# A change to a kernel

A Trainium2 kernel in raw Bass. Each change is traced through the code before it is run; then its result is given, and at the end why.

## The inputs

From the reference program:

~~~python
kernel_name = 'mk_early_fusion_d1_tok_img768_r4_a2e494'
~~~

The reference program's inputs, by name, type and shape:

~~~text
x: float32 [64, 1, 96, 96]
txt: float32 [64, 128, 192]
L0_tok_W: float32 [192, 256]
L0_attn_ln_g: float32 [192]
L0_attn_ln_b: float32 [192]
L0_attn_W_qkv: float32 [192, 576]
L0_attn_b_qkv: float32 [576]
L0_attn_qn_g: float32 [16]
L0_attn_qn_b: float32 [16]
L0_attn_kn_g: float32 [16]
L0_attn_kn_b: float32 [16]
L0_attn_W_proj: float32 [192, 192]
L0_attn_b_proj: float32 [192]
L0_ffn_gumbel_weights: float32 [3]
L0_ffn_n1l_g: float32 [192]
L0_ffn_n1l_b: float32 [192]
L0_ffn_n1s_g: float32 [192]
L0_ffn_n1s_b: float32 [192]
L0_ffn_w_qkv: float32 [192, 576]
L0_ffn_w_proj: float32 [192, 192]
L0_ffn_b_proj: float32 [192]
L0_ffn_n2l_g: float32 [192]
L0_ffn_n2l_b: float32 [192]
L0_ffn_n2s_g: float32 [192]
L0_ffn_n2s_b: float32 [192]
L0_ffn_w_fc1: float32 [192, 768]
L0_ffn_b_fc1: float32 [768]
L0_ffn_w_fc2: float32 [768, 192]
L0_ffn_b_fc2: float32 [192]
~~~

## The kernel

This version passes the check below. Parts that the changes do not touch are left out, as marked.

~~~python
from contextlib import ExitStack
import concourse.bass as bass
from concourse import mybir
F32 = mybir.dt.float32
F16 = mybir.dt.float16
ALU = mybir.AluOpType
ACT = mybir.ActivationFunctionType
AX_X = mybir.AxisListType.X
BATCH = 64
IMG = 36
TXT = 128
SEQ = IMG + TXT
D = 192
H = 12
HD = D // H
PK = 256
HID = 4 * D
EPS = 1e-5
PAIRS = BATCH // 2
LARGE = PAIRS // 2
KEEP = (D, D // 2, D // 3)
P = 128
C = 3
IMG_AT = (0, 64)
IMG_END = 64 + IMG
KT = D // 2
LO = D - P
BLK = 64
NPT = H // 2
HG = 3
NHG = H // HG
TILES = C * NHG
WS = 64.0
SCALE = HD ** -0.5
LOW_ROW = 32
NHT = HID // P
def heads_of(g):
    h = 2 * HG * (g // 2) + g % 2
    return slice(h, h + 2 * HG - 1, 2)
def at(n, per, k):
    if isinstance(n, int):
        return n * per + k
    j, off = n
    return j * (2 * per) + (off * per + k)
def later(n, k):
    return not isinstance(n, int) or n >= k
def build(nc, a):
    ctx = ExitStack()
    with ctx:
        def sb(name, shape, dt=F32):
            return ctx.enter_context(nc.sbuf_tensor(name, shape, dt))
        def sem(name):
            return ctx.enter_context(nc.semaphore(name))
        def sems(name):
            return [sem(f"{name}{i}") for i in range(2)]
        h1_dram = nc.dram_tensor("h1_scratch", [PAIRS, P, C * D], F32, kind="Internal").ap()
        x2_dram = nc.dram_tensor("x2_scratch", [PAIRS, P, C * D], F32, kind="Internal").ap()
        bank = [ctx.enter_context(nc.psum_tensor(f"bank{i}", [P, 512], F32)) for i in range(8)]
        SM = [bank[0], bank[1]]
        SE = [bank[2], bank[3]]
        TP = [bank[4], bank[5]]
        G0, G1 = bank[6], bank[7]
        QK_BANK = (G0, G1, G0)
        V_BANK = ((G1, 0), (G1, D), (G0, 0))
        O_BANK = (SE[0], SE[1], SE[0])
        Y_BANK = ((SE[1], 0), (SE[1], D), (SE[0], 0))
        def half(b):
            return b[:, :].bitcast(F16)
        def item(b):
            return half(TP[b])[:, 0:NPT * SEQ].rearrange("p (t s) -> p t s", t=NPT)
        idf = sb("idf", [P, P])
        idh = sb("idh", [P, P], F16)
# ... lines 73 to 107 left out
        ks = sb("ks", [P, C * H, BLK], F16)
        qT = [sb(f"qT{i}", [P, NPT, 2 * SEQ], F16) for i in range(2)]
        kT = [sb(f"kT{i}", [P, NPT, 2 * SEQ], F16) for i in range(2)]
        v1 = [sb(f"v1_{i}", [P, C, H, 32]) for i in range(2)]
        negmax = sb("negmax", [P, C, H])
        probs = sb("probs", [P, C, H, SEQ])
        oT = sb("oT", [P, 3, C, P])
        rden = sb("rden", [P, C, H])
# ... lines 116 to 149 left out
        s_qhi, s_khi, s_qlo, s_klo, s_mz = sem("q_hi"), sem("k_hi"), sem("q_lo"), sem("k_lo"), sem("shift_cleared")
        s_ktpe, s_kt, s_qtpe, s_qt = sem("k_transposed"), sem("kT_ready"), sem("q_transposed"), sem("qT_ready")
        s_sc, s_mx = sem("scores_for_max"), sem("max_taken")
        s_mh, s_ml = sem("max_hi"), sem("max_lo")
        s_qmpe, s_qm = sem("shifted_q_transposed"), sem("shifted_qT_ready")
# ... lines 155 to 167 left out
        UNITS = 2 * PAIRS
        def kind(n):
            if not 0 <= n < UNITS:
                return None
            return "A" if n < PAIRS else "L" if n < PAIRS + LARGE else "S"
        def run_steps(eng, step):
            n = -2
            while n <= UNITS:
                kinds = [kind(n + i) for i in (-1, 0, 1, 2)]
                end = n
                while [kind(end + i) for i in (-1, 0, 1, 2)] == kinds:
                    end += 1
                pairs = (end - n) // 2
                if n < 2 or n % 2 or pairs < 2:
                    step(n, n % 2, *kinds)
                    n += 1
                else:
                    with eng.Fori(n // 2, n // 2 + pairs) as j:
                        for u in range(2):
                            step((j, u), u, *kinds)
                    n += 2 * pairs
        def plus(n, k):
            return n + k if isinstance(n, int) else (n[0], n[1] + k)
        def pair_of(n, k):
            base = 0 if k == "A" else PAIRS
            return n - base if isinstance(n, int) else n[0] * 2 + (n[1] - base)
        def run_mlp(eng, mstep):
            for lo, hi, k in ((0, LARGE, "L"), (LARGE, PAIRS, "S")):
                n = lo
                for _ in range(2):
                    mstep(n, n % 2, k, k)
                    n += 1
                with eng.Fori(n // 2, (hi - 2) // 2) as j:
                    for u in range(2):
                        mstep((j, u), u, k, k)
                mstep(hi - 2, 0, k, k)
                mstep(hi - 1, 1, k, "S" if hi < PAIRS else None)
        def at_parity(n, per):
            return per * (n // 2 + 1) if isinstance(n, int) else n[0] * per + per * (n[1] // 2 + 1)
        def hin_count(n):
            return 16 * (n // 2 + 1 - PAIRS // 2) if isinstance(n, int) else \
                n[0] * 16 + 16 * (n[1] // 2 + 1 - PAIRS // 2)
        def resx_count(n):
            return at(n, C, C - C * PAIRS)
        def mlp_at(m, k, per, c):
            return at(m, per, c) if k == "L" else at(m, 3 * per, c - 2 * per * LARGE)
        def branch_parity(m, k, br):
            off = m if isinstance(m, int) else m[1]
            return (off if k == "L" else off + br) % 2
        @block.sync
        def _(sp):
            n_w = 0
            def load(dst, src):
                sp.dma_start(dst, src).then_inc(s_w, 16)
            def load_rows(dst, src):
                load(dst[:, 0, :], src[0:P, :])
                load(dst[0:LO, 1, :], src[P:D, :])
                load(dst[LO:P, 1, :], src[P:D, :])
# ... lines 226 to 245 left out
            def index(p):
                return p if isinstance(p, int) else sp.snap(p)
# ... lines 248 to 260 left out
            def store_unit(n, u, k):
                p = index(pair_of(n, k))
                sp.wait_ge(s_y, at(n, C, C))
                dst = h1_dram if k == "A" else x2_dram
                sp.dma_start(dst[bass.ds(p, 1), :, :].rearrange("o p f -> p (o f)"),
                             outb[u][:, :, :].rearrange("p c d -> p (c d)")).then_inc(s_stored[u], 16)
            def step(n, u, ko, kb, kf, kp):
                if kp:
                    load_unit(plus(n, 2), u, kp)
                if ko:
                    store_unit(plus(n, -1), 1 - u, ko)
            sp.wait_ge(s_zero, 1)
            run_steps(sp, step)
            for u in range(2):
                sp.wait_ge(s_stored[u], 16 * PAIRS)
            def mload(m, u):
                p = index(m if isinstance(m, int) else m[0] * 2 + m[1])
                for dst, src, s in ((x2in, x2_dram, s_mx2), (h1in, h1_dram, s_mh1)):
                    sp.dma_start(dst[u][:, :, :].rearrange("p c d -> p (c d)"),
                                 src[bass.ds(p, 1), :, :].rearrange("o p f -> p (o f)")).then_inc(s[u], 16)
            def mstep(m, u, kb, kf):
                if kf:
                    mload(plus(m, 1), 1 - u)
                p = index(m if isinstance(m, int) else m[0] * 2 + m[1])
                sp.wait_ge(m_y, at(m, 3, 3))
                both = a["out"].rearrange("(q b) s d -> q b s d", b=2)[bass.ds(p, 1), :, :, :]\
                    .rearrange("q b s d -> (q b) s d")
                sp.dma_start(both[:, IMG:SEQ, :].rearrange("b t d -> t b d"), outb[u][:, 0:2, :])\
                    .then_inc(s_out[u], 16)
                for b in range(2):
                    sp.dma_start(both[b:b + 1, 0:IMG, :].rearrange("b t d -> t (b d)"),
                                 outb[u][IMG_AT[b]:IMG_AT[b] + IMG, 2, :]).then_inc(s_out[u], 16)
# ... lines 293 to 297 left out
        def _(pool):
# ... lines 299 to 322 left out
            def power(n):
                pool.wait_ge(s_ve, at(n, 2, 2))
                nc.gpsimd.tensor_tensor(rstd[:, :, :], ve[:, :, :],
                                        neghalf[:, 0:2 * C].rearrange("p (a c) -> p a c", a=2),
                                        ALU.pow).then_inc(s_rstd, 1)
            def residual(n, u, k):
                pool.wait_ge(s_xn, at(n, C, C))
                if k == "A":
                    pool.wait_ge(s_tokin[u], at_parity(n, 32))
                    pool.wait_ge(s_toksb, at(n, 1, 1))
                else:
                    pool.wait_ge(s_resx, resx_count(n))
                if later(n, 2):
                    pool.wait_ge(s_y, at(plus(n, -2), C, C))
                nc.gpsimd.tensor_tensor(resb[u][:, :, :], (hin if k == "A" else resx)[u][:, :, :],
                                        b_prj[k][:, :].unsqueeze(1).to_broadcast([P, C, D]),
                                        ALU.add).then_inc(s_resb, 1)
            def gain(n, k):
                if k != "A":
                    return
                pool.wait_ge(s_sq, at(n, 1, 1))
                nc.gpsimd.tensor_tensor(qk[:, :, :, :], qk[:, :, :, :],
                                        gains[:, :, :].unsqueeze(2).to_broadcast([P, 2, C, D]),
                                        ALU.mult).then_inc(s_qkg, 1)
            def lows(n, src, dst, s_hi, s_lo):
                pool.wait_ge(s_hi, at(n, 1, 1))
                nc.gpsimd.tensor_tensor(dst[:, :, D:2 * P], src[:, :, P:D], dst[:, :, P:D],
                                        ALU.subtract).then_inc(s_lo, 1)
                nc.gpsimd.tensor_tensor(dst[:, :, 2 * P:3 * P], src[:, :, 0:P], dst[:, :, 0:P],
                                        ALU.subtract).then_inc(s_lo, 1)
            def clear_shift(n):
                if later(n, 1):
                    pool.wait_ge(s_qmpe, at(plus(n, -1), 2, 2))
                zero = zeros[:, 0:1].unsqueeze(2).to_broadcast([P, C * H, 2])
                nc.gpsimd.tensor_tensor(qs[:, :, 2 * HD:2 * HD + 2], zero, zero, ALU.add).then_inc(s_mz, 1)
            def step(n, u, ko, kb, kf, kp):
                if kf:
                    gain(plus(n, 1), kf)
                if ko:
                    lows(plus(n, -1), on, os_, s_ohi, s_olo)
                if kf:
                    residual(plus(n, 1), 1 - u, kf)
                    clear_shift(plus(n, 1))
                if kp:
                    power(plus(n, 2))
                    lows(plus(n, 2), xn, xs, s_xhi, s_xlo)
            pool.wait_ge(s_wv, SETUP_STEPS)
            run_steps(pool, step)
            def mfront(m, u):
                pool.wait_ge(m_ve, at(m, 1, 1))
                nc.gpsimd.tensor_tensor(rstd[:, 0, :], ve[:, 0, :], neghalf[:, 0:C], ALU.pow).then_inc(m_rstd, 1)
            def mres(m, u, k):
                for s in (s_mx2, s_mh1):
                    pool.wait_ge(s[u], at_parity(m, 16))
                if later(m, 2):
                    pool.wait_ge(m_y, at(plus(m, -2), 3, 3))
                nc.gpsimd.tensor_tensor(resb[u][:, :, :], x2in[u][:, :, :], h1in[u][:, :, :],
                                        ALU.add).then_inc(m_r1, 1)
                pool.wait_ge(m_r1, at(m, 1, 1))
                nc.gpsimd.tensor_tensor(resb[u][:, :, :], resb[u][:, :, :],
                                        b_fc2[k][:, :].unsqueeze(1).to_broadcast([P, C, D]),
                                        ALU.add).then_inc(m_res, 1)
            def mstep(m, u, kb, kf):
                if kf:
                    mfront(plus(m, 1), 1 - u)
                mres(m, u, kb)
            mfront(0, 0)
            run_mlp(pool, mstep)
        @block.scalar
        def _(act):
            def tok_copy(n, u, k):
                if k != "A":
                    return
                act.wait_ge(s_tokmm, at(n, 1, 1))
                if later(n, 2):
                    act.wait_ge(s_xn, at(plus(n, -2), C, C))
                    act.wait_ge(s_resb, at(plus(n, -2), 1, 1))
                nc.scalar.activation(hin[u][0:IMG_END, 2, :], G1[0:IMG_END, 0:D], ACT.Copy).then_inc(s_toksb, 1)
            def x_high(n):
                act.wait_ge(s_xn, at(n, C, C))
                if later(n, 1):
                    act.wait_ge(s_xtpe, at(plus(n, -1), 2, 2))
                nc.scalar.activation(xs[:, :, 0:D], xn[:, :, :], ACT.Copy).then_inc(s_xhi, 1)
            def rows_copy(n, dst, s_pe, s_done, i):
                c0, cn = ((0, 2), (2, 1))[i]
                if dst is xt and i == 0 and later(n, 1):
                    act.wait_ge(s_vmm, at(plus(n, -1), 2, 2))
                act.wait_ge(s_pe, at(n, 2, i + 1))
                nc.scalar.activation(dst[:, c0:c0 + cn, :, :].rearrange("p c t n -> p (c t n)"),
                                     half(TP[i])[:, 0:3 * cn * P], ACT.Copy).then_inc(s_done, 1)
            def qk_copy(n, c):
                act.wait_ge(s_qkmm, at(n, C, c + 1))
                if c == 0 and later(n, 1):
                    act.wait_ge(s_qlo, at(plus(n, -1), 1, 1))
                nc.scalar.activation(qk[:, :, c, :],
                                     QK_BANK[c][:, 0:2 * D].rearrange("p (a d) -> p a d", a=2),
                                     ACT.Copy, scale=1.0 / WS).then_inc(s_qk, 1)
            def v_copy(n, u, chunks):
                c0, cn = chunks[0], len(chunks)
                bk, o = V_BANK[c0]
                act.wait_ge(s_vmm, at(n, 2, 1 if c0 < 2 else 2))
                if c0 == 0 and later(n, 2):
                    act.wait_ge(s_otpe, at(plus(n, -2), 2, 2))
                nc.scalar.activation(v1[u][:, c0:c0 + cn, :, 0:HD],
                                     bk[:, o:o + cn * D].rearrange("p (c h d) -> p c h d", c=cn, h=H),
                                     ACT.Copy, scale=1.0 / WS).then_inc(s_v, 1)
            def qk_square(n, k):
                if k != "A":
                    return
                act.wait_ge(s_qk, at(n, C, C))
                nc.scalar.activation(sq[:, :, :, :], qk[:, :, :, :], ACT.Square).then_inc(s_sq, 1)
            def head_power(n, k):
                if k != "A":
                    return
                act.wait_ge(s_hve, at(n, 1, 1))
                nc.scalar.activation(hrstd[:, :], hvar[:, :], ACT.Ln).then_inc(s_hln, 1)
                act.wait_ge(s_hln, at(n, 1, 1))
                nc.scalar.activation(hrstd[:, :], hrstd[:, :], ACT.Exp, scale=-0.5).then_inc(s_hrstd, 1)
            def k_high(n, k):
                if k == "A":
                    act.wait_ge(s_qkb, at(n, 1, 1))
                else:
                    act.wait_ge(s_qk, at(n, C, C))
                if later(n, 1):
                    act.wait_ge(s_ktpe, at(plus(n, -1), 2, 2))
                src = qk[:, 1, :, :].rearrange("p c (h d) -> p (c h) d", h=H).unsqueeze(2)
                nc.scalar.activation(ks[:, :, 0:2 * HD].rearrange("p g (r d) -> p g r d", r=2),
                                     src.to_broadcast([P, C * H, 2, HD]), ACT.Copy).then_inc(s_khi, 1)
            def q_high(n):
                if later(n, 1):
                    act.wait_ge(s_qmpe, at(plus(n, -1), 2, 2))
                src = qk[:, 0, :, :].rearrange("p c (h d) -> p (c h) d", h=H).unsqueeze(2)
                dst = qs[:, :, :].rearrange("p g (r d) -> p g r d", d=HD)[:, :, 0:4:3, :]
                nc.scalar.activation(dst, src.to_broadcast([P, C * H, 2, HD]), ACT.Copy,
                                     scale=SCALE).then_inc(s_qhi, 1)
            def heads_copy(n, dst, s_pe, s_done):
                act.wait_ge(s_pe, at(n, 2, 2))
                nc.scalar.activation(dst[:, :, SEQ:2 * SEQ], item(1), ACT.Copy).then_inc(s_done, 1)
            def exps(n, tiles):
                for t in tiles:
                    c, g = divmod(t, NHG)
                    rows = P if c < 2 else IMG_END
                    act.wait_ge(s_st, at(n, TILES, t + 1))
                    if t == 0 and later(n, 1):
                        act.wait_ge(s_otpe, at(plus(n, -1), 2, 2))
                    nc.scalar.activation(probs[0:rows, c, heads_of(g), :],
                                         SE[t % 2][0:rows, 0:HG * SEQ].rearrange("p (h s) -> p h s", h=HG),
                                         ACT.Exp).then_inc(s_ex, 1)
            def o_copy(n):
                for b in range(2):
                    act.wait_ge(s_otpe, at(n, 2, b + 1))
                    if b == 0 and later(n, 1):
                        act.wait_ge(s_onpe, at(plus(n, -1), C, C))
                    o = SM[b][:, 0:3 * SEQ].rearrange("p (g s) -> p g s", g=3)
                    nc.scalar.activation(oT[:, :, b, :], o[:, :, 0:TXT], ACT.Copy).then_inc(s_ot, 1)
                    nc.scalar.activation(oT[:, :, 2, IMG_AT[b]:IMG_AT[b] + IMG], o[:, :, TXT:SEQ],
                                         ACT.Copy).then_inc(s_ot, 1)
            def o_high(n):
                act.wait_ge(s_on, at(n, C, C))
                if later(n, 1):
                    act.wait_ge(s_oupe, at(plus(n, -1), 2, 2))
                nc.scalar.activation(os_[:, :, 0:D], on[:, :, :], ACT.Copy).then_inc(s_ohi, 1)
            def step(n, u, ko, kb, kf, kp):
                prev, nx, n2, v = plus(n, -1), plus(n, 1), plus(n, 2), 1 - u
                if kf:
                    qk_copy(nx, 0)
                    qk_copy(nx, 1)
                    qk_copy(nx, 2)
                    qk_square(nx, kf)
                if kp:
                    tok_copy(n2, u, kp)
                if ko:
                    o_high(prev)
                if kf:
                    head_power(nx, kf)
                if ko:
                    rows_copy(prev, ou, s_oupe, s_ou, 0)
                    rows_copy(prev, ou, s_oupe, s_ou, 1)
                if kf:
                    v_copy(nx, v, (0, 1))
                    v_copy(nx, v, (2,))
                if kb:
                    heads_copy(n, qT[u], s_qmpe, s_qm)
                if kf:
                    k_high(nx, kf)
                if kb:
                    exps(n, range(0, 6))
                if kf:
                    q_high(nx)
                if kb:
                    exps(n, range(6, 8))
                if kf:
                    heads_copy(nx, kT[v], s_ktpe, s_kt)
                if kb:
                    exps(n, range(8, 10))
                if kp:
                    x_high(n2)
                if kb:
                    exps(n, range(10, TILES))
                if kf:
                    heads_copy(nx, qT[v], s_qtpe, s_qt)
                if kb:
                    o_copy(n)
                if kp:
                    rows_copy(n2, xt, s_xtpe, s_xt, 0)
                    rows_copy(n2, xt, s_xtpe, s_xt, 1)
            act.wait_ge(s_wv, SETUP_STEPS)
            run_steps(act, step)
            def mfront(m, u):
                act.wait_ge(m_xn, at(m, C, C))
                if later(m, 1):
                    act.wait_ge(m_tpe, at(plus(m, -1), 2, 2))
                nc.scalar.activation(xs[:, :, 0:D], xn[:, :, :], ACT.Copy).then_inc(m_hi, 1)
            def gelus(m, k, branch, row):
                for t in range(NHT):
                    act.wait_ge(m_f1, mlp_at(m, k, NHT, NHT * branch + t + 1))
                    if t == 0:
                        if later(m, 1) or branch >= 2:
                            act.wait_ge(m_f2, mlp_at(m, k, 3, 3 * (branch - 1)))
                    nc.scalar.activation(gT[branch_parity(m, k, branch)][:, t, :],
                                         bank[t % 3][:, 0:C * P], ACT.Gelu,
                                         bias=b_fc1[:, row, t:t + 1], scale=1.0 / WS).then_inc(m_g, 1)
            def mstep(m, u, kb, kf):
                for br, row in enumerate((0,) if kb == "L" else (1, 2, 3)):
                    gelus(m, kb, br, row)
                    if br == 0 and kf:
                        mfront(plus(m, 1), 1 - u)
            mfront(0, 0)
            run_mlp(act, mstep)
        @block.vector
        def _(dve):
            steps = [0]
            def link(ins):
                ins.then_inc(s_wv, 1)
                steps[0] += 1
                dve.wait_ge(s_wv, steps[0])
            V = nc.vector
            link(V.memset(both_rows[:, :], 0.0))
# ... lines 561 to 564 left out
            def split(dst, raw):
                link(V.tensor_copy(dst[:, 0, :], raw[:, 0, :]))
                link(V.tensor_copy(dst[:, 2, :], raw[:, 1, :]))
                link(V.tensor_tensor(dst[:, 1, :], raw[:, 0, :], dst[:, 0, :], ALU.subtract))
                link(V.memset(dst[LO:P, 3, :], 0.0))
                link(V.tensor_tensor(dst[0:LO, 3, :], raw[0:LO, 1, :], dst[0:LO, 2, :], ALU.subtract))
            def center(t, lanes):
                v = t.rearrange("p (g d) -> p g d", d=HD)
                link(V.tensor_reduce(out=gmean[:, lanes, :], in_=v, op=ALU.add, axis=AX_X))
                link(V.tensor_scalar(gmean[:, lanes, :], gmean[:, lanes, :], 1.0 / HD, None, ALU.mult))
                link(V.tensor_tensor(v, v, gmean[:, lanes, :].unsqueeze(2).to_broadcast([P, 24, HD]),
                                     ALU.subtract))
# ... lines 577 to 636 left out
            def norm_stats(n, h, s_st, s_ag, s_v, lanes):
                for c in range(C):
                    V.bn_stats(out=stats[:, c, :], in_=h[:, c, :]).then_inc(s_st, 1)
                dve.wait_ge(s_st, at(n, C, C))
                V.memset(carrier[:, :], 0.0)
                for c in range(C):
                    V.bn_aggr(out=mv[:, c, :], in_=stats[:, c, :]).then_inc(s_ag, 1)
                dve.wait_ge(s_ag, at(n, C, C))
                for lane, (mul, add) in enumerate(lanes):
                    V.tensor_scalar(ve[:, lane, :], mv[:, :, 1], mul, add, ALU.mult, ALU.add).then_inc(s_v, 1)
            def lows(n, src, dst, s_hi, s_lo):
                dve.wait_ge(s_hi, at(n, 1, 1))
                V.tensor_tensor(dst[:, :, D:2 * P], src[:, :, P:D], dst[:, :, P:D],
                                ALU.subtract).then_inc(s_lo, 1)
                V.tensor_tensor(dst[:, :, 2 * P:3 * P], src[:, :, 0:P], dst[:, :, 0:P],
                                ALU.subtract).then_inc(s_lo, 1)
            def x_stats(n, u, k):
                if k == "A":
                    dve.wait_ge(s_tokin[u], at_parity(n, 32))
                    dve.wait_ge(s_toksb, at(n, 1, 1))
                else:
                    dve.wait_ge(s_hin[u], hin_count(n))
                norm_stats(n, hin[u], s_stats, s_aggr, s_ve, ((1.0 + EPS, EPS * EPS), (1.0, EPS)))
# ... lines 660 to 672 left out
            def head_variance(n, k):
                if k != "A":
                    return
                dve.wait_ge(s_sq, at(n, 1, 1))
                V.tensor_reduce(out=hvar[:, :], in_=sq[:, :, :, :].rearrange("p a c (h d) -> p (a c h) d", h=H),
                                op=ALU.add, axis=AX_X).then_inc(s_hvar, 1)
                dve.wait_ge(s_hvar, at(n, 1, 1))
                V.tensor_scalar(hvar[:, :], hvar[:, :], 1.0 / HD, EPS, ALU.mult, ALU.add).then_inc(s_hve, 1)
            def head_norm(n, k):
                if k != "A":
                    return
                heads = qk[:, :, :, :].rearrange("p a c (h d) -> p (a c h) d", h=H)
                dve.wait_ge(s_hrstd, at(n, 1, 1))
                V.scalar_tensor_tensor(out=newton[:, :], in0=hrstd[:, :], scalar=-0.5, in1=hrstd[:, :],
                                       op0=ALU.mult, op1=ALU.mult).then_inc(s_newton, 1)
                dve.wait_ge(s_newton, at(n, 3, 1))
                V.tensor_tensor(newton[:, :], newton[:, :], hvar[:, :], ALU.mult).then_inc(s_newton, 1)
                dve.wait_ge(s_newton, at(n, 3, 2))
                V.scalar_tensor_tensor(out=hrstd[:, :], in0=newton[:, :], scalar=1.5, in1=hrstd[:, :],
                                       op0=ALU.add, op1=ALU.mult).then_inc(s_newton, 1)
                dve.wait_ge(s_newton, at(n, 3, 3))
                dve.wait_ge(s_qkg, at(n, 1, 1))
                V.tensor_tensor(heads, heads, hrstd[:, :].unsqueeze(2).to_broadcast([P, 72, HD]),
                                ALU.mult).then_inc(s_qkn, 1)
                dve.wait_ge(s_qkn, at(n, 1, 1))
                V.tensor_tensor(qk[:, :, :, :], qk[:, :, :, :],
                                shifts[:, :, :].unsqueeze(2).to_broadcast([P, 2, C, D]),
                                ALU.add).then_inc(s_qkb, 1)
            def k_low(n):
                dve.wait_ge(s_khi, at(n, 1, 1))
                V.tensor_tensor(ks[:, :, 3 * HD:4 * HD],
                                qk[:, 1, :, :].rearrange("p c (h d) -> p (c h) d", h=H), ks[:, :, 0:HD],
                                ALU.subtract).then_inc(s_klo, 1)
            def q_low(n):
                dve.wait_ge(s_qhi, at(n, 1, 1))
                V.scalar_tensor_tensor(out=qs[:, :, HD:2 * HD],
                                       in0=qk[:, 0, :, :].rearrange("p c (h d) -> p (c h) d", h=H),
                                       scalar=SCALE, in1=qs[:, :, 0:HD], op0=ALU.mult,
                                       op1=ALU.subtract).then_inc(s_qlo, 1)
            def heads_copy(n, dst, s_pe, s_done):
                dve.wait_ge(s_pe, at(n, 2, 1))
                V.tensor_copy(dst[:, :, 0:SEQ], item(0)).then_inc(s_done, 1)
            def maxes(n, tiles):
                for t in tiles:
                    c, g = divmod(t, NHG)
                    rows = P if c < 2 else IMG_END
                    dve.wait_ge(s_sc, at(n, TILES, t + 1))
                    V.tensor_reduce(out=negmax[0:rows, c, heads_of(g)],
                                    in_=SM[t % 2][0:rows, 0:HG * SEQ].rearrange("p (h s) -> p h s", h=HG),
                                    op=ALU.max, axis=AX_X, negate=True).then_inc(s_mx, 1)
            def shift(n):
                dve.wait_ge(s_mx, at(n, TILES, TILES))
                nm = negmax[:, :, :].rearrange("p c h -> p (c h)")
                V.tensor_copy(qs[:, :, 2 * HD], nm).then_inc(s_mh, 1)
                dve.wait_ge(s_mh, at(n, 1, 1))
                V.tensor_tensor(qs[:, :, 2 * HD + 1], nm, qs[:, :, 2 * HD], ALU.subtract).then_inc(s_ml, 1)
            def o_norm(n, c):
                o = O_BANK[c][:, 0:3 * P].rearrange("p (h e) -> p h e", h=H)
                dve.wait_ge(s_onpe, at(n, C, c + 1))
                V.reciprocal(rden[:, c, :], o[:, :, HD]).then_inc(s_rden, 1)
                dve.wait_ge(s_rden, at(n, C, c + 1))
                if c == 0 and later(n, 1):
                    dve.wait_ge(s_ohi, at(plus(n, -1), 1, 1))
                V.tensor_tensor(on[:, c, :].rearrange("p (h d) -> p h d", h=H), o[:, :, 0:HD],
                                rden[:, c, :].unsqueeze(2).to_broadcast([P, H, HD]),
                                ALU.mult).then_inc(s_on, 1)
            def adds(n, u):
                dve.wait_ge(s_resb, at(n, 1, 1))
                if later(n, 2):
                    dve.wait_ge(s_stored[u], at_parity(plus(n, -2), 16))
                for c in range(C):
                    bk, o = Y_BANK[c]
                    dve.wait_ge(s_ype, at(n, 2, 1 if c < 2 else 2))
                    V.scalar_tensor_tensor(out=outb[u][:, c, :], in0=bk[:, o:o + D], scalar=1.0 / WS,
                                           in1=resb[u][:, c, :], op0=ALU.mult, op1=ALU.add).then_inc(s_y, 1)
            def step(n, u, ko, kb, kf, kp):
                prev, nx, n2, v = plus(n, -1), plus(n, 1), plus(n, 2), 1 - u
                if kb:
                    maxes(n, (0, 1))
                if ko:
                    o_norm(prev, 0)
                    o_norm(prev, 1)
                if kb:
                    maxes(n, (2, 3))
                if ko:
                    o_norm(prev, 2)
                if kb:
                    maxes(n, (4, 5))
                if kf:
                    head_variance(nx, kf)
                if kb:
                    maxes(n, (6, 7))
                    maxes(n, (8, 9))
                if kf:
                    head_norm(nx, kf)
                if kb:
                    maxes(n, (10, 11))
                    shift(n)
                if ko:
                    adds(prev, v)
                if kb:
                    heads_copy(n, qT[u], s_qmpe, s_qm)
                if kp:
                    x_stats(n2, u, kp)
                if kf:
                    k_low(nx)
                if kp:
                    x_norm(n2, u, kp)
                if kf:
                    q_low(nx)
                    heads_copy(nx, kT[v], s_ktpe, s_kt)
                if kf:
                    heads_copy(nx, qT[v], s_qtpe, s_qt)
            dve.wait_ge(s_zero, 1)
            run_steps(dve, step)
            def mfront(m, u):
                dve.wait_ge(s_mx2[u], at_parity(m, 16))
                norm_stats(m, x2in[u], m_stats, m_aggr, m_ve, ((1.0, EPS),))
                dve.wait_ge(m_rstd, at(m, 1, 1))
                if later(m, 1):
                    dve.wait_ge(m_hi, at(plus(m, -1), 1, 1))
                for c in range(C):
                    V.tensor_scalar(xn[:, c, :], x2in[u][:, c, :], mv[:, c, 0:1], rstd[:, 0, c:c + 1],
                                    ALU.subtract, ALU.mult).then_inc(m_xn, 1)
                dve.wait_ge(m_xn, at(m, C, C))
                lows(m, xn, xs, m_hi, m_lo)
            def mT_copy(m, u):
                for i, (c0, cn) in enumerate(((0, 2), (2, 1))):
                    dve.wait_ge(m_tpe, at(m, 2, i + 1))
                    V.tensor_copy(mT[:, :, :].rearrange("p t (c n) -> p c t n", c=C)[:, c0:c0 + cn, :, :],
                                  half(TP[i])[:, 0:cn * 3 * P].rearrange("p (c t n) -> p c t n", c=cn, t=3))\
                        .then_inc(m_t, 1)
            def madds(m, u, k):
                dve.wait_ge(m_res, at(m, 1, 1))
                if later(m, 2):
                    dve.wait_ge(s_out[u], at_parity(plus(m, -2), 48))
                for c in range(C):
                    dve.wait_ge(m_f2, mlp_at(m, k, C, C * (0 if k == "L" else 2) + c + 1))
                    V.tensor_tensor(outb[u][:, c, :], yacc[c][:, 0:D], resb[u][:, c, :],
                                    ALU.add).then_inc(m_y, 1)
            yacc = (bank[3], G0, G1)
            def mstep(m, u, kb, kf):
                if kf:
                    mfront(plus(m, 1), 1 - u)
                    mT_copy(plus(m, 1), 1 - u)
                madds(m, u, kb)
            mfront(0, 0)
            mT_copy(0, 0)
            run_mlp(dve, mstep)
        @block.tensor
        def _(pe):
# ... lines 824 to 845 left out
            def split_product(out, lhs, w, cols, bias=None):
                if bias is not None:
                    mm(out, both_rows[:, :], bias[:, cols], start=True, stop=False)
                for i, (t, slot) in enumerate(((0, 0), (0, 1), (2, 0), (1, 2), (1, 3))):
                    last = mm(out, lhs[:, t, :], w[:, slot, cols], start=i == 0 and bias is None, stop=i == 4)
                return last
            def transposes_rows(src, s_inc, before):
                for i, chunks in enumerate(((0, 1), (2,))):
                    before(i)
                    for m, c in enumerate(chunks):
                        for t in range(3):
                            last = tr(half(TP[i])[:, (3 * m + t) * P:(3 * m + t + 1) * P],
                                      src[:, c, t * P:(t + 1) * P], idh[:, :])
                    last.then_inc(s_inc, 1)
            def transposes_heads(src, s_inc, before):
                for b in range(2):
                    before(b)
                    r = IMG_AT[b]
                    for t in range(NPT):
                        tr(half(TP[b])[:, t * SEQ:t * SEQ + TXT],
                           src[:, H * b + 2 * t:H * b + 2 * t + 2, :].rearrange("p a k -> p (a k)"), idh[:, :])
                    for t in range(NPT):
                        last = tr(half(TP[b])[:, t * SEQ + TXT:(t + 1) * SEQ],
                                  src[r:r + IMG, 2 * H + 2 * t:2 * H + 2 * t + 2, :]
                                  .rearrange("p a k -> p (a k)"), idh[r:r + IMG, r:r + IMG])
                    last.then_inc(s_inc, 1)
            def tok(n, u, k):
                if k != "A":
                    return
                pe.wait_ge(s_tokin[u], at_parity(n, 32))
                if later(n, 1):
                    pe.wait_ge(s_qk, at(plus(n, -1), C, 2))
                for t in range(2):
                    last = mm(G1[0:IMG_END, 0:D], patches[u][:, t, :], tokw[:, t, :], start=t == 0, stop=t == 1)
                last.then_inc(s_tokmm, 1)
            def x_transposes(n):
                pe.wait_ge(s_xlo, at(n, 2, 2))
                def before(i):
                    if later(n, 1):
                        pe.wait_ge(s_qt, at(plus(n, -1), 2, 2))
                transposes_rows(xs, s_xtpe, before)
            def qk_product(n, k, c):
                if c == 0:
                    pe.wait_ge(s_xt, at(n, 2, 2))
                    if later(n, 1):
                        pe.wait_ge(s_v, at(plus(n, -1), 2, 2))
                elif c == 2:
                    pe.wait_ge(s_qk, at(n, C, 1))
                split_product(QK_BANK[c][:, 0:2 * D], xt[:, c, :, :], w_qkv[k],
                              slice(0, 2 * D), b_row[k]).then_inc(s_qkmm, 1)
            def v_product(n, k, chunks, kp):
                pe.wait_ge(s_qk, at(n, C, 2 if chunks[0] == 0 else 3))
                if kp == "A" and chunks[0] == 0:
                    pe.wait_ge(s_toksb, at(plus(n, 1), 1, 1))
                for c in chunks:
                    bk, o = V_BANK[c]
                    last = split_product(bk[:, o:o + D], xt[:, c, :, :], w_qkv[k], slice(2 * D, 3 * D),
                                         b_row[k])
                last.then_inc(s_vmm, 1)
            def k_transposes(n):
                pe.wait_ge(s_klo, at(n, 1, 1))
                def before(b):
                    if later(n, 1):
                        pe.wait_ge(s_qm, at(plus(n, -1), 2, 2))
                    else:
                        pe.wait_ge(s_xt, at(n, 2, 2))
                transposes_heads(ks, s_ktpe, before)
            def q_transposes(n):
                pe.wait_ge(s_qlo, at(n, 1, 1))
                pe.wait_ge(s_mz, at(n, 1, 1))
                def before(b):
                    pe.wait_ge(s_kt, at(n, 2, 2))
                transposes_heads(qs, s_qtpe, before)
            def scores(n, u, tiles, bank_of, keys_out, s_free, s_done):
                lhs, rhs = (kT[u], qT[u]) if keys_out else (qT[u], kT[u])
                for t in tiles:
                    c, g = divmod(t, NHG)
                    if t >= 2:
                        pe.wait_ge(s_free, at(n, TILES, t - 1))
                    for i in range(HG):
                        h = heads_of(g).start + 2 * i
                        r = BLK * (h % 2)
                        cols = slice(i * SEQ, (i + 1) * SEQ)
                        for b in ((c,) if c < 2 else (0, 1)):
                            o = SEQ * b + (0 if c < 2 else TXT)
                            m = TXT if c < 2 else BLK if b == 0 else IMG
                            if c == 2 and i == 0 and b == 0:
                                m = IMG_END
                            q = 0 if c < 2 else IMG_AT[b]
                            last = mm(bank_of[t % 2][q:q + m, cols], lhs[r:r + BLK, h // 2, o:o + m],
                                      rhs[r:r + BLK, h // 2, SEQ * b:SEQ * (b + 1)], start=True, stop=True)
                    last.then_inc(s_done, 1)
            def max_scores(n, u, tiles):
                if tiles[0] == 0:
                    pe.wait_ge(s_kt, at(n, 2, 2))
                    pe.wait_ge(s_qt, at(n, 2, 2))
                    if later(n, 1):
                        pe.wait_ge(s_ot, at(plus(n, -1), 4, 4))
                scores(n, u, tiles, SM, False, s_mx, s_sc)
            def exp_scores(n, u, tiles):
                if tiles[0] == 0:
                    if later(n, 1):
                        pe.wait_ge(s_y, at(plus(n, -1), C, C))
                    pe.wait_ge(s_qm, at(n, 2, 2))
                scores(n, u, tiles, SE, True, s_ex, s_st)
            def shift(n, ko, kf):
                pe.wait_ge(s_ml, at(n, 1, 1))
                def before(b):
                    if ko:
                        pe.wait_ge(s_ou, at(plus(n, -1), 2, 2))
                    else:
                        pe.wait_ge(s_xt, at(plus(n, 1), 2, 2))
                transposes_heads(qs, s_qmpe, before)
            def pv_text(n, u, b, groups):
                for g in groups:
                    for h in range(4 * g, 4 * g + 4):
                        q = 32 * (h % 4)
                        mm(SM[b][q:q + 32, g * SEQ:(g + 1) * SEQ], v1[u][:, b, h, :], probs[:, b, h, :],
                           start=g == 0, stop=False, tile_position=(0, q), skip_group_check=True)
            def pv_first(n, u, b):
                pe.wait_ge(s_ex, at(n, TILES, NHG * (b + 1)))
                if b == 0:
                    pe.wait_ge(s_v, at(n, 2, 2))
                pv_text(n, u, b, (0, 1, 2) if b == 0 else (0, 1))
            def pv_rest(n, u):
                pe.wait_ge(s_ex, at(n, TILES, TILES))
                pv_text(n, u, 1, (2,))
                for b in range(2):
                    r = IMG_AT[b]
                    for h in range(H):
                        g, q = h // 4, 32 * (h % 4)
                        last = mm(SM[b][q:q + 32, g * SEQ:(g + 1) * SEQ], v1[u][r:r + IMG, 2, h, :],
                                  probs[r:r + IMG, 2, h, :], start=False, stop=g == 2, tile_position=(r, q),
                                  skip_group_check=True)
                    last.then_inc(s_otpe, 1)
            def o_transposes(n, c):
                if c == 0:
                    pe.wait_ge(s_ot, at(n, 4, 4))
                elif c == 2:
                    pe.wait_ge(s_on, at(n, C, 1))
                for g in range(3):
                    last = tr(O_BANK[c][:, g * P:(g + 1) * P], oT[:, g, c, :], idf[:, :])
                last.then_inc(s_onpe, 1)
            def ou_transposes(n, kf):
                pe.wait_ge(s_olo, at(n, 2, 2))
                def before(i):
                    if kf:
                        pe.wait_ge(s_xt, at(plus(n, 2), 2, 2))
                transposes_rows(os_, s_oupe, before)
            def proj(n, k):
                pe.wait_ge(s_ou, at(n, 2, 2))
                pe.wait_ge(s_on, at(n, C, C))
                for c in range(C):
                    bk, o = Y_BANK[c]
                    last = split_product(bk[:, o:o + D], ou[:, c, :, :], w_prj[k], slice(0, D))
                    if c:
                        last.then_inc(s_ype, 1)
            def step(n, u, ko, kb, kf, kp):
                prev, nx, n2 = plus(n, -1), plus(n, 1), plus(n, 2)
                if kb:
                    max_scores(n, u, (0, 1))
                if kf:
                    qk_product(nx, kf, 0)
                    qk_product(nx, kf, 1)
                if ko:
                    o_transposes(prev, 0)
                    o_transposes(prev, 1)
                if kf:
                    qk_product(nx, kf, 2)
                if kb:
                    max_scores(n, u, (2, 3))
                if ko:
                    o_transposes(prev, 2)
                if kb:
                    max_scores(n, u, (4, 5))
                if kp:
                    tok(n2, u, kp)
                if kb:
                    max_scores(n, u, (6, 7))
                if ko:
                    ou_transposes(prev, kf)
                if kb:
                    max_scores(n, u, (8, 9))
                if ko:
                    proj(prev, ko)
                if kb:
                    max_scores(n, u, (10, 11))
                if kf:
                    v_product(nx, kf, (0, 1), kp)
                if kb:
                    shift(n, ko, kf)
                if kf:
                    v_product(nx, kf, (2,), kp)
                if kb:
                    exp_scores(n, u, range(0, 6))
                    pv_first(n, u, 0)
                    exp_scores(n, u, range(6, 8))
                if kf:
                    k_transposes(nx)
                if kb:
                    exp_scores(n, u, range(8, 10))
                    pv_first(n, u, 1)
                    exp_scores(n, u, range(10, TILES))
                if kf:
                    q_transposes(nx)
                if kb:
                    pv_rest(n, u)
                if kp:
                    x_transposes(n2)
            pe.wait_ge(s_zero, 1)
            run_steps(pe, step)
            yacc = (bank[3], G0, G1)
            def mT_transposes(m):
                pe.wait_ge(m_lo, at(m, 2, 2))
                def before(i):
                    if later(m, 1):
                        pe.wait_ge(m_t, at(plus(m, -1), 2, 2))
                transposes_rows(xs, m_tpe, before)
            def fc1(m, k, br):
                rows = D if k == "L" else KEEP[br]
                for t in range(NHT):
                    if later(m, 1) or br or t >= 3:
                        pe.wait_ge(m_g, mlp_at(m, k, NHT, NHT * br + t - 2))
                    o = bank[t % 3][:, 0:C * P]
                    cols = slice(t * P, (t + 1) * P)
                    if rows == D:
                        passes = ((0, 0), (1, 0), (0, 2), (2, 1), (3, 1))
                        r = P
                    else:
                        passes = ((0, 0), (1, 0), (0, 2))
                        r = rows
                    for i, (slot, xtile) in enumerate(passes):
                        last = mm(o, w_fc1[k][0:r, slot, cols], mT[0:r, xtile, :], start=i == 0,
                                  stop=i == len(passes) - 1)
                    last.then_inc(m_f1, 1)
            def fc2(m, k, br, n_br):
                w = w_fc2[0 if k == "L" else br + 1]
                ch = D if k == "L" else KEEP[br]
                g = gT[branch_parity(m, k, br)]
                pe.wait_ge(m_g, mlp_at(m, k, NHT, NHT * (br + 1)))
                for c in range(C):
# ... lines 1087 to 1089 left out
                    for t in range(NHT):
                        last = mm(yacc[c][:, 0:ch], g[:, t, c * P:(c + 1) * P], w[:, t, :],
                                  start=br == 0 and t == 0, stop=br == n_br - 1 and t == NHT - 1,
                                  skip_group_check=True)
                    last.then_inc(m_f2, 1)
            def mstep(m, u, kb, kf):
                n_br = 1 if kb == "L" else 3
                fc1(m, kb, 0)
                for br in range(1, n_br):
                    fc1(m, kb, br)
                    fc2(m, kb, br - 1, n_br)
                if kf:
                    mT_transposes(plus(m, 1))
                fc2(m, kb, n_br - 1, n_br)
                if kf:
                    pe.wait_ge(m_t, at(plus(m, 1), 2, 2))
# ... lines 1106 to 1108 left out
NORMS = ("attn_ln_g", "attn_ln_b", "ffn_n1l_g", "ffn_n1l_b", "ffn_n1s_g", "ffn_n1s_b",
         "ffn_n2l_g", "ffn_n2l_b", "ffn_n2s_g", "ffn_n2s_b")
SETUP_LOADS = 1 + 5 * 3 + 1 + 3 * len(NORMS) + 6 + 4
AFTER_QKV = 3 + 23 + 14 + 4
SETUP_STEPS = 104
def kernel(x, txt, L0_tok_W, L0_attn_ln_g, L0_attn_ln_b, L0_attn_W_qkv, L0_attn_b_qkv, L0_attn_qn_g,
# ... lines 1115 to 1137 left out
    a = {k: nc.dram_tensor(f"in_{k}", v.shape, mybir.dt.from_np(v.dtype), kind="ExternalInput").ap()
         for k, v in arrays.items()}
    a["out"] = nc.dram_tensor("out_0", (BATCH, SEQ, D), F32, kind="ExternalOutput").ap()
# ... lines 1141 to 1144 left out
~~~

## The check

Each version is built for the chip and then run in the instruction-level simulator with its race detector on. The run must end, and the outputs must be finite and agree with the reference within bounds. A version can fail by a data race, a semaphore race, a deadlock, NaN or inf, wrong values, a read of memory that it has not written, or a refusal by the build. The simulator fills memory that was never written with NaN and refuses most reads of bytes that still belong to an earlier tile. The race detector takes semaphore waits and drains, with what follows from them, as order. Queue order serves between TensorE's matmuls and transposes, except in the row-tile case below; on another engine it does not order a compute instruction's write after an earlier compute instruction's read, whatever the distance. It also counts as data races, when nothing orders them, two engines on one PSUM bank and 32-partition quadrant, reads included; two matmuls from different row tiles of one tiling mode into one bank and quadrant; and two Pool instructions in which different Q7 cores both read or both write the same 16 partitions, the cores being counted from each operand's start partition. A wait on an engine's compute instruction covers its earlier compute instructions. Most reads of SBUF or PSUM bytes last written under another tensor's name are refused, padding included.

## Change 1, to the kernel above

~~~diff
--- before.py
+++ after.py
@@ -356,11 +356,10 @@
                 zero = zeros[:, 0:1].unsqueeze(2).to_broadcast([P, C * H, 2])
                 nc.gpsimd.tensor_tensor(qs[:, :, 2 * HD:2 * HD + 2], zero, zero, ALU.add).then_inc(s_mz, 1)
             def step(n, u, ko, kb, kf, kp):
-                if kf:
-                    gain(plus(n, 1), kf)
                 if ko:
                     lows(plus(n, -1), on, os_, s_ohi, s_olo)
                 if kf:
+                    gain(plus(n, 1), kf)
                     residual(plus(n, 1), 1 - u, kf)
                     clear_shift(plus(n, 1))
                 if kp:
@@ -503,10 +502,11 @@
                     v_copy(nx, v, (2,))
                 if kb:
                     heads_copy(n, qT[u], s_qmpe, s_qm)
+                    exps(n, range(0, 4))
                 if kf:
                     k_high(nx, kf)
                 if kb:
-                    exps(n, range(0, 6))
+                    exps(n, range(4, 6))
                 if kf:
                     q_high(nx)
                 if kb:
@@ -763,15 +763,14 @@
                 if kb:
                     maxes(n, (6, 7))
                     maxes(n, (8, 9))
-                if kf:
-                    head_norm(nx, kf)
-                if kb:
                     maxes(n, (10, 11))
                     shift(n)
                 if ko:
                     adds(prev, v)
                 if kb:
                     heads_copy(n, qT[u], s_qmpe, s_qm)
+                if kf:
+                    head_norm(nx, kf)
                 if kp:
                     x_stats(n2, u, kp)
                 if kf:
@@ -781,7 +780,6 @@
                 if kf:
                     q_low(nx)
                     heads_copy(nx, kT[v], s_ktpe, s_kt)
-                if kf:
                     heads_copy(nx, qT[v], s_qtpe, s_qt)
             dve.wait_ge(s_zero, 1)
             run_steps(dve, step)
@@ -962,11 +960,11 @@
                         q = 32 * (h % 4)
                         mm(SM[b][q:q + 32, g * SEQ:(g + 1) * SEQ], v1[u][:, b, h, :], probs[:, b, h, :],
                            start=g == 0, stop=False, tile_position=(0, q), skip_group_check=True)
-            def pv_first(n, u, b):
+            def pv_first(n, u, b, groups):
                 pe.wait_ge(s_ex, at(n, TILES, NHG * (b + 1)))
-                if b == 0:
+                if b == 0 and groups[0] == 0:
                     pe.wait_ge(s_v, at(n, 2, 2))
-                pv_text(n, u, b, (0, 1, 2) if b == 0 else (0, 1))
+                pv_text(n, u, b, groups)
             def pv_rest(n, u):
                 pe.wait_ge(s_ex, at(n, TILES, TILES))
                 pv_text(n, u, 1, (2,))
@@ -1004,26 +1002,27 @@
                 prev, nx, n2 = plus(n, -1), plus(n, 1), plus(n, 2)
                 if kb:
                     max_scores(n, u, (0, 1))
-                if kf:
-                    qk_product(nx, kf, 0)
-                    qk_product(nx, kf, 1)
                 if ko:
                     o_transposes(prev, 0)
                     o_transposes(prev, 1)
                 if kf:
-                    qk_product(nx, kf, 2)
+                    qk_product(nx, kf, 0)
                 if kb:
                     max_scores(n, u, (2, 3))
                 if ko:
                     o_transposes(prev, 2)
+                if kf:
+                    qk_product(nx, kf, 1)
                 if kb:
                     max_scores(n, u, (4, 5))
-                if kp:
-                    tok(n2, u, kp)
+                if kf:
+                    qk_product(nx, kf, 2)
                 if kb:
                     max_scores(n, u, (6, 7))
                 if ko:
                     ou_transposes(prev, kf)
+                if kp:
+                    tok(n2, u, kp)
                 if kb:
                     max_scores(n, u, (8, 9))
                 if ko:
@@ -1038,13 +1037,13 @@
                     v_product(nx, kf, (2,), kp)
                 if kb:
                     exp_scores(n, u, range(0, 6))
-                    pv_first(n, u, 0)
+                    pv_first(n, u, 0, (0, 1, 2))
                     exp_scores(n, u, range(6, 8))
                 if kf:
                     k_transposes(nx)
                 if kb:
                     exp_scores(n, u, range(8, 10))
-                    pv_first(n, u, 1)
+                    pv_first(n, u, 1, (0, 1))
                     exp_scores(n, u, range(10, TILES))
                 if kf:
                     q_transposes(nx)
~~~

### Trace

1. The diff, hunk by hunk.
 - Pool `step`: `gain(nx)` (multiplies `qk`, waits `s_sq`, raises `s_qkg`) moves behind `lows(prev, on, os_, s_ohi, s_olo)`.
 - ACT `step`: `exps(n, 0..3)` moves ahead of `k_high(nx)`; tiles 4 and 5 stay behind it (`SE`, `probs`, `s_st`, `s_ex`, `ks`, `s_qkb`).
 - DVE `step`: `head_norm(nx)` (`qk`, `hrstd`, `newton`, `s_qkb`) moves behind `maxes(10, 11)`, `shift`, `adds` and the `s_qmpe` `heads_copy`.
 - DVE `step`, end: two `if kf:` blocks are merged.
 - PE `pv_first`: gains a `groups` argument.
 - PE `step`: `qk_product(nx, 0/1/2)` is spread among `max_scores` and `o_transposes`; `tok(n2)` moves from before `max_scores(6, 7)` to after `ou_transposes(prev)` (`G0`, `G1`, `SE`, `TP`, `s_tokmm`, `s_olo`).
 - PE `step`, later: the calls of `pv_first` pass the groups.

2. Pool: is anything ahead of `gain` waiting for `gain`? `lows(prev)` waits `s_ohi`, raised by ACT `o_high(prev)`, which waits `s_on >= 3(n-1)+3` from DVE `o_norm(prev, 0..2)`. On DVE those sit among `maxes(0..3)`, before `head_variance` and `head_norm`, so none of them needs `s_qkg`. As for memory, `lows` touches `on` and `os_` while `gain` touches `qk`; both start at partition 0 over 128 partitions, so the Q7 cores keep their own partitions. This hunk alone orders cleanly.

3. ACT: `exps(n, 0..3)` waits `s_st`, from PE `exp_scores`. Its first tile waits `s_y` for n-1 (DVE `adds(prev)`) and `s_qm >= 2n+2` (one `heads_copy` on DVE, one on ACT). Does any of these need `k_high(nx)`? `adds(prev)` and the DVE copy now stand before `head_norm`, and the ACT copy stands before `exps`, so no. In the other direction, `k_high(nx)` waits `s_qkb` from `head_norm(nx)`, which needs `s_hrstd` (ACT `head_power`, earlier) and `s_qkg`. PE tiles 4 and 5 wait `s_ex` for tiles 2 and 3, already issued. `k_transposes(nx)` waits `s_klo` after `pv_first(0)` and tiles 6 and 7; tile 6 waits `s_ex` of tile 4, which ACT reaches after `k_high`. The chain moves forward.

4. DVE: does `head_norm` in its later place lose an order on `qk`? It waits `s_hrstd` and `s_qkg`, and `k_low`/`q_low` still follow `s_khi`/`s_qhi`, which descend from `s_qkb`. The merged `if kf:` leaves the instruction sequence as it was.

5. `pv_first`: with b = 0 and groups (0, 1, 2) the `s_v` wait is taken, as `groups[0] == 0`; with b = 1 it is not taken and groups are (0, 1). The same matmuls are emitted in the same order.

6. PE products: is a bank overwritten early? `qk_product(nx, 0)` into `G0` waits `s_xt` and `s_v` for nx-1, so the earlier V reads of `G0` and `G1` are over. `qk_product(nx, 1)` into `G1` has no wait of its own; the last `G1` users are the V chunks just covered and `tok(nx)` of the step before, whose copy `s_toksb` is waited for by that step's `v_product`. `qk_product(nx, 2)` reuses `G0` after `s_qk >= 3nx+1`. `tok(n2)` into `G1` waits `s_qk` for nx up to its second chunk. The banks are guarded.

7. `head_variance(nx)` stands between DVE `maxes(4, 5)` and `maxes(6, 7)` and needs all three `qk_copy`s. PE issues `qk_product(nx, 2)` after `max_scores(4, 5)`, whose tiles wait only `s_mx` of tiles 2 and 3. DVE has passed those, so this closes.

8. PE `tok` after `ou_transposes`: who does `ou_transposes(prev)` depend on? It opens with `pe.wait_ge(s_olo, at(n, 2, 2))`. `s_olo` comes from Pool `lows(prev)`, which waits `s_ohi`, raised only in ACT `o_high(prev)`. The ACT `step` is unchanged there: three `qk_copy`, `qk_square`, then `if kp: tok_copy(n2, u, kp)`, then `if ko: o_high(prev)`. `tok_copy` holds `act.wait_ge(s_tokmm, at(n, 1, 1))`, and `s_tokmm` is raised by `last.then_inc(s_tokmm, 1)` in PE `tok(n2)`. PE now reaches `tok(n2)` only past `ou_transposes(prev)`. The question is whether a step exists with both `ko` and `kp == "A"`.

9. First trips. Step -2: `kp` = kind(0) = "A", no `ko`; `tok(0)` runs and `s_tokmm` = 1. Step -1: `kf` = A, `kp` = A, no `ko`; `tok(1)` gives 2. Step 0: `ko` = kind(-1) = None, so no `ou_transposes` and no `o_high`; `tok(2)` gives 3. Step 1 has n < 2, so it is emitted unrolled, with `ko` = kind(0) = "A", `kf` = kind(2) = "A" and `kp` = kind(3) = "A".

10. Step 1 by hand.
 - PE: `max_scores(0..7)`, `o_transposes(0, 0..2)` and `qk_product(2, 0..2)` pass; then `ou_transposes(0, "A")` waits `s_olo >= at(0, 2, 2) = 2`.
 - Pool: `lows(0)` waits `s_ohi >= at(0, 1, 1) = 1` before its increments.
 - ACT: `qk_copy(2, ...)` and `qk_square(2)` pass, then `tok_copy(3)` waits `s_tokmm >= at(3, 1, 1) = 4`, with `o_high(0)` behind it.
 - `s_tokmm` stands at 3; the fourth increment is `tok(3)`, behind PE's blocked wait.
 
 Could an engine step over its wait? Each wait sits in that engine's own instruction stream. The Trainium skill calls the ACT queue strict FIFO, and says TensorE's reorder window only pulls weight loads ahead while matmuls stay in program order. In the printed lines no other instruction raises `s_tokmm`, `s_ohi` or, for item 0, `s_olo`. In the old order `tok(n2)` preceded `ou_transposes`, so the loop was open.

11. The rest of the machine at that point: DVE is held at `maxes(1, (8, 9))`, since PE has not issued those scores. Nothing on DVE or SP feeds the three semaphores. A middle step such as n = 10 would have the same cycle (`ko`, `kp` both "A"), while late steps with `kp` "L" would not, as `tok` and `tok_copy` return at once; the run never gets that far.

12. Weighing. No unordered access turned up in the moved products, the normalisation or the exponentials. The cycle PE `ou_transposes(0)` → Pool `lows(0)` → ACT `o_high(0)` behind `tok_copy(3)` → PE `tok(3)` is independent of timing and arises in step 1 on every schedule. The left-out lines do not enter it. The forecast is a deadlock.

Verdict before the run: it deadlocks (chance of passing: 2 in 100).

### Result

The version deadlocked.

~~~text
DeadlockException: Deadlock detected!
simulate(): machine quiescent with 14 timeline(s) still parked — deadlock:
  Core 0: ACT waits for PE, PE waits for PL, PL waits for ACT.
  The program has branches, so an instruction said to be still to come may never run.
  Core 0: ACT is stuck at I-1167 (EventSemaphore, just before kernel.py:399): tok_multiplied (Sem111) is 3 and must be >= 4. PE I-6289 (Matmult, kernel.py:877) would add 1, but comes 12 instructions after I-6275, where PE is stuck; 2 more instructions would add to it.
  Core 0: PE is stuck at I-6275 (EventSemaph
~~~

## Trying a fix

Steps 8 to 10 found this fault. ACT's `tok_multiplied` at 3, needing 4, is `tok_copy(3)`; PE I-6289 is a matmul of `tok(3)`, 12 instructions past I-6275, the `s_olo` wait. The message is cut there. A repair must issue `tok(n2)` before `ou_transposes(prev)`.

~~~diff
--- before.py
+++ after.py
@@ -1020,8 +1020,8 @@
                 if kb:
                     max_scores(n, u, (6, 7))
+                if kp:
+                    tok(n2, u, kp)
                 if ko:
                     ou_transposes(prev, kf)
-                if kp:
-                    tok(n2, u, kp)
                 if kb:
                     max_scores(n, u, (8, 9))
~~~

`tok(n2)` waits for its input and the second `qk_copy(nx)`, both reachable before `o_high(prev)`, so the cycle opens. It still follows `max_scores(6, 7)` and all three products, and `s_qk` guards `G1`. No count changes. The remaining risk is a race hidden behind the deadlock in the moved `head_norm`, `gain` or `exps`; their printed waits appear sufficient, though `x_norm` is left out. Chance of passing: 92 in 100.

The patched version passed the check.

The run confirms that the cycle is gone and that no hidden race shows; the patched version was not run on a chip. The patch cures the fault and gives up only `tok(n2)` behind `ou_transposes(prev)`. "A repair must issue `tok(n2)` before `ou_transposes(prev)`" is too strong: by the code, putting ACT's `o_high(prev)` before `tok_copy(n2)` would also break the cycle and keep that place. No run tested this.

## Why change 1 failed

The rule that decides the case comes from the code: in-order streams must not wait on one another in a circle. The earlier kernel was protected because PE issued `tok` ahead of `ou_transposes`, so ACT could pass `tok_copy` and reach `o_high`. The patch restores that order. A chip would hang too; the Trainium skill's hang page names unsatisfiable semaphore waits as a cause.

The trace in hindsight. The forecast was right. Steps 8 to 10 decided it, and they hold.

Step 6 overreaches on "waited for by that step's `v_product`": for nx = 0 the preceding step -2 has no `kf`, so no `v_product` runs. There the order comes through `s_xt`: ACT raises it in `rows_copy(0, xt, ...)`, behind `tok_copy(0)` in the same step, and a wait on an engine's compute instruction covers its earlier compute instructions. The conclusion on `G1` is unaffected.

The trace named no second fault, and the patched version's pass shows none.

To carry over. When a block is moved across a wait on one engine, follow that wait back through each raising engine's program order, and check that no earlier wait there needs the moved block, in every kind of step where both blocks are active.
